# A change to a kernel

A Trainium2 kernel in raw Bass. Each change is traced through the code before it is run; then its result is given, and at the end why.

## The inputs

From the reference program:

~~~python
kernel_name = 'mk_macaron_d1_jaxref_r8_c68d62'
_drawn_inputs = setup_inputs
def setup_inputs(seed: int=0):
    np.random.seed(seed)
    _w = jnp.asarray
    def _L0_attn_setup():
        import jax, jax.numpy as jnp
        import numpy as np
        SHIFTS = (-32, -16, -4, -1, 1, 4, 16, 32)
        LN_EPS = 1e-05
        key = jax.random.key(seed)
        k_x, k_g, k_v, k_gm, k_bt = jax.random.split(key, 5)
        B, L, D = (4, 512, 128)
        n = len(SHIFTS) + 1
        scale = 1.0 / np.sqrt(D)
        x = jax.random.normal(k_x, (B, L, D), dtype=jnp.float32)
        gate_W = jax.random.normal(k_g, (n * D, D), dtype=jnp.float32) * scale
        value_W = jax.random.normal(k_v, (D, D), dtype=jnp.float32) * scale
        gamma = jnp.ones((D,), dtype=jnp.float32)
        beta = jnp.zeros((D,), dtype=jnp.float32)
        return {'x': x, 'gate_W': gate_W, 'value_W': value_W, 'gamma': gamma, 'beta': beta}
    _L0_attn_in = _L0_attn_setup()
    def _L0_ffn_setup():
        import jax, jax.numpy as jnp
        import numpy as np
        HIDDEN = 128
        NUM_EXPERTS = 8
        TOP_K = 2
        key = jax.random.key(seed)
        k_x, k_r, k_w1, k_w2 = jax.random.split(key, 4)
        x = jax.random.normal(k_x, (4, 256, HIDDEN), dtype=jnp.float32)
        router_w = jax.random.normal(k_r, (NUM_EXPERTS, HIDDEN), dtype=jnp.float32) * HIDDEN ** (-0.5)
        w1 = jax.random.normal(k_w1, (NUM_EXPERTS, HIDDEN, 2 * HIDDEN), dtype=jnp.float32) * HIDDEN ** (-0.5)
        w2 = jax.random.normal(k_w2, (NUM_EXPERTS, 2 * HIDDEN, HIDDEN), dtype=jnp.float32) * (2 * HIDDEN) ** (-0.5)
        return {'x': x, 'router_w': router_w, 'w1': w1, 'w2': w2}
    _L0_ffn_in = _L0_ffn_setup()
    _d = {'L0_attn_x': _L0_attn_in['x'], 'L0_attn_gate_W': _L0_attn_in['gate_W'], 'L0_attn_value_W': _L0_attn_in['value_W'], 'L0_attn_gamma': _L0_attn_in['gamma'], 'L0_attn_beta': _L0_attn_in['beta'], 'L0_ffn_router_w': _L0_ffn_in['router_w'], 'L0_ffn_w1': _L0_ffn_in['w1'], 'L0_ffn_w2': _L0_ffn_in['w2']}
    _x0 = _d['L0_attn_x']
    _d['L0_attn_x'] = jax.random.normal(jax.random.fold_in(jax.random.key(seed), 1), (4, 1024, 128), dtype=_x0.dtype)
    del _x0
    return _d
def setup_inputs(seed=0):
    import zlib
    import numpy as np
    out = dict(_drawn_inputs(seed))
    spreads = {'L0_attn_gamma': (1.0, 0.2), 'L0_attn_beta': (0.0, 0.1)}
    factors = {}
    for name, (base, spread) in spreads.items():
        noise = np.random.default_rng([zlib.crc32(name.encode()), seed]).standard_normal(out[name].shape)
        drawn = base * np.exp(spread * noise) if base else spread * noise
        out[name] = jnp.asarray(drawn.astype(out[name].dtype))
    for name, factor in factors.items():
        out[name] = (out[name] * factor).astype(out[name].dtype)
    return out
~~~

## The kernel

This version passes the check below. Parts that the changes do not touch are left out, as marked.

~~~python
from contextlib import ExitStack
import concourse.bass as bass
from concourse import mybir
F32 = mybir.dt.float32
I32 = mybir.dt.int32
U32 = mybir.dt.uint32
ALU = mybir.AluOpType
ACT = mybir.ActivationFunctionType
AX_X = mybir.AxisListType.X
P = 128
SHIFTS = (0, -32, -16, -4, -1, 1, 4, 16, 32)
LN_EPS = 1e-05
BELOW_ALL = -3.0e38
GUESS = float(0x5F3759DF)
def macaron_program(nc, x_in, gate_W, value_W, gamma, beta, router_w, w1, w2, out):
    BATCH, SEQ, D = x_in.shape
    E, _, FF = w1.shape
    FH = FF // P
    NS = len(SHIFTS)
    U = NS + 1
    HALO = max(SHIFTS)
    TPS = SEQ // P
    HALF = SEQ // 2
    HT = TPS // 2
    TOPK = 2
    TILES = TOPK * TPS + E - 1
    PAIRS = (TILES + 1) // 2
    NSEG = 2 * BATCH
    NG = (NSEG - 1) * PAIRS
    NDENSE = 2 * E
    CHUNKS = 4
    CT = 2 * PAIRS // CHUNKS
    NU, NTB, NY, NTH, NW = 4, 2, 4, 6, 4
    GROUPS = 4
    TG = TPS // GROUPS
    RING = 4
    assert D == P and FH == 2 and TPS == E == 8 and PAIRS % CHUNKS == 0 and PAIRS % NY == 0
    ROUTER_IN = {0: 1, 5: 2, 11: 3}
    RANK_IN = {1: 1, 7: 2, 13: 3}
    MIXW_ROUNDS = (range(0, 4), range(4, 8), range(8, U))
    MIXW_IN = {8: 0, 9: 1, 10: 2}
    ROUTED = {2: (4, 5, 8), 4: (5, 2, 4), 5: (6, 2, 4), 6: (7, 3, 5)}
    NORM2_AT = {(1, 3): 0, (2, 10): 1, (3, 10): 2, (4, 10): 3}
    MIXED_AT = {(1, 11): 0, (3, 8): 1, (4, 8): 2, (5, 8): 3}
    UNITS_AT = {0: {(1, 3): 2, (1, 4): 3, (1, 5): 3, (1, 6): 3, (1, 7): 3, (1, 8): 3, (1, 9): 3}}
    for s in range(1, BATCH):
        UNITS_AT[s] = {(s + 1, 10): 4, (s + 1, 11): 4, **{(s + 2, q): 2 for q in range(6)}}
    LOAD_AT = {(2, 1): 3, (3, 2): 4, (4, 9): 5, (5, 9): 6, (6, 9): 7}
    MOVES = [("to", 1), ("to", 2), ("to", 3), ("from", 1), ("to", 4), ("from", 2)]
    for n in range(5, NSEG):
        MOVES += [("from", n - 2), ("to", n)]
    MOVES += [("from", NSEG - 2), ("from", NSEG - 1)]
    def units_at(n, q):
        for s, at in UNITS_AT.items():
            if (n, q) in at:
                before = sum(c for k, c in at.items() if k < (n, q))
                return s, range(before, before + at[n, q])
        return 0, range(0)
    def pair_of(n, q):
        return (n - 1) * PAIRS + q
    def place_of(G):
        return G // PAIRS + 1, G % PAIRS
    def use_of(n):
        return (n - 1) // 2
    def seq_of(n):
        return n % BATCH
    def tiles_of(pair):
        return 2 if pair % PAIRS < PAIRS - 1 or TILES % 2 == 0 else 1
    x_tiles = x_in.rearrange("b s d -> (b s) d").rearrange("(n p) d -> p n d", p=P)
    out_tiles = out.rearrange("b s d -> (b s) d").rearrange("(n p) d -> p n d", p=P)
    rows = TILES * P
    xs = [nc.dram_tensor(f"xs{k}", (rows, D), F32, kind="Internal").ap() for k in range(2)]
    ys = [nc.dram_tensor(f"ys{k}", (rows, D), F32, kind="Internal").ap() for k in range(2)]
    xs_tiles = [a.rearrange("(n p) d -> p n d", p=P) for a in xs]
    ys_tiles = [a.rearrange("(n p) d -> p n d", p=P) for a in ys]
    with ExitStack() as ctx:
        def sb(name, shape, dt=F32):
            return ctx.enter_context(nc.sbuf_tensor(name, shape, dt))
        def psum(name, shape):
            return ctx.enter_context(nc.psum_tensor(name, shape, F32))
        def sem(name):
            return ctx.enter_context(nc.semaphore(name))
        x_res = sb("x_res", [P, BATCH * TPS, D])
        w1d = sb("w1d", [P, E, FF])
        w2s = sb("w2s", [P, E, FF])
        w1s = sb("w1s", [P, NW, 2, FF])
        mix_raw = sb("mix_raw", [P, U, D])
        mixT = sb("mixT", [P, U, P])
# ... lines 89 to 102 left out
        xd = sb("xd", [P, 2, HALF])
        hd = sb("hd", [P, 2, FH, HALF])
        w_all = sb("w_all", [P, 2, E, TPS])
        xn2 = sb("xn2", [P, TPS, D])
        xm = sb("xm", [P, 2, HALF])
        xg = sb("xg", [P, 2, 2 * PAIRS, D])
        xT = sb("xT", [P, 2, 2 * P])
        hT = sb("hT", [P, 2, 2, FH, P])
        y = sb("y", [P, NY, 2, D])
        g = sb("g", [P, TOPK, TPS, D])
        th = sb("th", [P, NTH, SEQ])
        prod = sb("prod", [P, 2, SEQ])
        acc = sb("acc", [P, SEQ])
# ... lines 116 to 127 left out
        incl = sb("incl", [P, E, TPS])
        full = sb("full", [P, E, TPS])
        need = sb("need", [P, 3, E])
        place = sb("place", [P, E, TPS])
        where = sb("where", [P, TOPK, E, TPS])
        slot_f = sb("slot_f", [P, TOPK, TPS])
        slot = sb("slot", [P, RING, TOPK, TPS], U32)
        wk = sb("wk", [P, RING, TOPK, TPS])
        past = sb("past", [1, 2 * PAIRS, E])
        of_tile = sb("of_tile", [1, 2 * PAIRS])
        expert = sb("expert", [1, RING, 2 * PAIRS], I32)
        ps_u = psum("ps_u", [P, NU, 512])
        ps_d = psum("ps_d", [P, 512])
        ps_t = psum("ps_t", [P, NTB, 512])
        ps_r = psum("ps_r", [P, 512])
        logits = ps_r[:, 0:TPS * E].rearrange("p (j e) -> p j e", e=E)
        ranks = ps_r[:, 64:128].rearrange("p (e j) -> p e j", e=E)
        totals = ps_r[:, 128:192]
        s_x = [sem(f"x_in_{b}") for b in range(BATCH)]
        s_w, s_rt, s_mixw, s_gb = (sem(f"{k}_in") for k in ("weights", "router", "mix_weights", "gamma_beta"))
        s_zeros, s_xs0 = sem("zeros_ready"), [sem(f"xs_cleared_{k}") for k in range(2)]
        s_clear, s_ident, s_const = sem("consts_cleared"), sem("ident_ready"), sem("dve_consts_ready")
        s_turned, s_tevac = sem("turned"), sem("turned_copied")
        s_u, s_uread = sem("product_ready"), sem("product_read")
        s_dense, s_dread = sem("dense_down_done"), sem("dense_added")
        s_w1d = sem("w1_dense_in")
        s_w1 = [sem(f"w1_in_{k}") for k in range(NW)]
        s_down, s_yread = sem("down_done"), sem("y_copied")
        s_ystore = [sem(f"y_stored_{r}") for r in range(NY)]
        s_xg = [[sem(f"rows_in_{k}_{c}") for c in range(CHUNKS)] for k in range(2)]
        s_scat = [sem(f"rows_scattered_{k}") for k in range(2)]
        s_gath = [sem(f"rows_gathered_{k}") for k in range(GROUPS)]
        s_link = sem("dve_link")
        s_xn, s_lgt, s_gap, s_tanh = sem("xn_ready"), sem("logits_ready"), sem("gap_ready"), sem("tanh_ready")
        s_cnt, s_rank, s_slot, s_exp = sem("choice_ready"), sem("ranks_ready"), sem("slots_ready"), sem("experts_ready")
        s_comb, s_xn2 = sem("combined"), sem("xn2_ready")
        s_gate, s_mixed, s_omix = sem("gate_used"), sem("mixed_ready"), sem("mix_added")
        s_out = sem("out_stored")
        def x_seq(b):
            return x_res[:, b * TPS:(b + 1) * TPS, :]
        def turn_uses():
            keys = [("router", 0), ("route", 0, 0), ("route", 0, 1)]
            for i in range(NDENSE):
                if i in ROUTER_IN:
                    keys += [("route", ROUTER_IN[i], k) for k in range(2)]
                if i in MIXW_IN:
                    keys.append(("mixw", MIXW_IN[i]))
            for n in range(1, NSEG):
                keys += [("x", pair_of(n, 0)), ("x", pair_of(n, 1))]
                for q in range(PAIRS):
                    if q + 2 < PAIRS:
                        keys.append(("x", pair_of(n, q + 2)))
                    if (n, q) in MIXED_AT:
                        keys += [("mixed", MIXED_AT[n, q], k) for k in range(2)]
                    if (n, q) in NORM2_AT:
                        keys += [("norm2", NORM2_AT[n, q], k) for k in range(2)]
                    if n in ROUTED and q == ROUTED[n][1]:
                        keys += [("route", ROUTED[n][0], k) for k in range(2)]
            return {key: i for i, key in enumerate(keys)}
        def product_uses():
            keys = [("dense", i, k) for i in range(NDENSE) for k in range(FH)]
            for n in range(1, NSEG):
                keys.append(("up", pair_of(n, 0)))
                for q in range(PAIRS):
                    if q + 1 < PAIRS:
                        keys.append(("up", pair_of(n, q + 1)))
                    s, units = units_at(n, q)
                    keys += [("mix", s, i) for i in units]
            return {key: i for i, key in enumerate(keys)}
        def w1_loads(G):
            return 16 * sum(tiles_of(g) for g in range(G % NW, G + 1, NW))
# ... lines 199 to 202 left out
        def _(sp):
            def clear(k):
                for c in range(0, TILES, 4):
                    w = min(4, TILES - c)
                    sp.dma_start(xs_tiles[k][:, c:c + w, :],
                                 zeros[:, 0:w * D].rearrange("p (n d) -> p n d", d=D)).then_inc(s_xs0[k], 16)
            def load_x(b):
                sp.dma_start(x_seq(b), x_tiles[:, b * TPS:(b + 1) * TPS, :]).then_inc(s_x[b], 16)
            load_x(0)
            sp.dma_start(rt_raw[:], router_w).then_inc(s_rt, 16)
            load_x(1)
            sp.dma_start(w1d[:], w1.rearrange("e d f -> d e f")).then_inc(s_w1d, 16)
            for k in range(FH):
                sp.dma_start(w2s[:, :, k * D:(k + 1) * D],
                             w2.rearrange("e (k p) d -> p k e d", p=P)[:, k, :, :]).then_inc(s_w, 16)
            sp.wait_ge(s_zeros, 1)
            clear(1)
            load_x(2)
            clear(0)
            load_x(3)
            sp.dma_start(mix_raw[:, 0:1, :], value_W.rearrange("(u e) d -> e u d", e=P)).then_inc(s_mixw, 16)
            sp.dma_start(mix_raw[:, 1:U, :], gate_W.rearrange("(u e) d -> e u d", e=P)).then_inc(s_mixw, 16)
            sp.dma_start(gamma_b[:], gamma.rearrange("(a d) -> a d", a=1).partition_broadcast(P)).then_inc(s_gb, 16)
            sp.dma_start(beta_b[:], beta.rearrange("(a d) -> a d", a=1).partition_broadcast(P)).then_inc(s_gb, 16)
            def load_rows(n):
                sp.wait_ge(s_scat[n % 2], 16 * TOPK * TPS * (use_of(n) + 1))
                if n >= 3:
                    sp.wait_ge(s_turned, turn_at["x", pair_of(n - 2, PAIRS - 1)] + 1)
                for c in range(CHUNKS):
                    w = slice(c * CT, min((c + 1) * CT, TILES))
                    sp.dma_start(xg[:, n % 2, w, :], xs_tiles[n % 2][:, w, :]).then_inc(s_xg[n % 2][c], 16)
            def load_w1(G):
                n, q = place_of(G)
                if q == 0:
                    sp.wait_ge(s_exp, n)
                if G >= NW:
                    sp.wait_ge(s_u, product_at["up", G - NW] + 1)
                for t in range(tiles_of(G)):
                    e = sp.value_load(expert[0:1, n % RING, 2 * q + t:2 * q + t + 1], min_val=0, max_val=E - 1)
                    sp.dma_start(w1s[:, G % NW, t, :], w1[bass.ds(e, 1), :, :].rearrange("a d f -> d (a f)")).then_inc(s_w1[G % NW], 16)
            def store_y(G):
                n, q = place_of(G)
                if n >= 3 and q == 0:
                    for k in range(GROUPS):
                        sp.wait_ge(s_gath[k], 16 * TOPK * TG * (n - 2))
                sp.wait_ge(s_yread, G + 1)
                t = tiles_of(G)
                sp.dma_start(ys_tiles[n % 2][:, 2 * q:2 * q + t, :], y[:, G % NY, 0:t, :]).then_inc(s_ystore[G % NY], 16)
            def store_out(n):
                for k in range(GROUPS):
                    sp.wait_ge(s_comb, (n - 1) * GROUPS + k + 1)
                    w = slice(seq_of(n) * TPS + k * TG, seq_of(n) * TPS + (k + 1) * TG)
                    sp.dma_start(out_tiles[:, w, :], x_res[:, w, :]).then_inc(s_out, 16)
            for G in range(NW):
                load_w1(G)
            load_rows(1)
            load_rows(2)
            for n in range(1, NSEG):
                for q in range(PAIRS):
                    if (n, q) in LOAD_AT:
                        load_rows(LOAD_AT[n, q])
                    if pair_of(n, q) + NW < NG:
                        load_w1(pair_of(n, q) + NW)
                    store_y(pair_of(n, q))
                if n - 1 >= BATCH:
                    store_out(n - 1)
            store_out(NSEG - 1)
            sp.wait_ge(s_out, 16 * GROUPS * BATCH)
        @block.tensor
        def _(pe):
            held = {}
            def turn_bank(key):
                n = turn_at[key]
                if n >= NTB:
                    pe.wait_ge(s_tevac, n - NTB + 1)
                return ps_t[:, n % NTB, :]
            def product_bank(key):
                n = product_at[key]
                if n >= NU:
                    pe.wait_ge(s_uread, n - NU + 1)
                return ps_u[:, n % NU, :]
            def turn_rows(G):
                n, q = place_of(G)
                pe.wait_ge(s_xg[n % 2][2 * q // CT], 16 * (use_of(n) + 1))
                if q == 0:
                    pe.wait_ge(s_exp, n)
                held[G] = [pe.value_load(expert[0:1, n % RING, 2 * q + t:2 * q + t + 1], min_val=0, max_val=E - 1)
                           for t in range(tiles_of(G))]
                bank = turn_bank(("x", G))
                for t in range(tiles_of(G)):
                    i = pe.transpose(bank[:, t * P:(t + 1) * P], xg[:, n % 2, 2 * q + t, :], ident[:])
                i.then_inc(s_turned, 1)
            def up(G):
                pe.wait_ge(s_tevac, turn_at["x", G] + 1)
                pe.wait_ge(s_w1[G % NW], w1_loads(G))
                bank = product_bank(("up", G))
                for t in range(tiles_of(G)):
                    for k in range(FH):
                        c = (t * FH + k) * P
                        i = pe.matmul(bank[:, c:c + P], w1s[:, G % NW, t, k * P:(k + 1) * P],
                                      xT[:, G % 2, t * P:(t + 1) * P], start=True, stop=True)
                i.then_inc(s_u, 1)
            def down(G):
                pe.wait_ge(s_uread, product_at["up", G] + 1)
                if G:
                    pe.wait_ge(s_yread, G)
                else:
                    pe.wait_ge(s_dread, NDENSE)
                for t in range(tiles_of(G)):
                    for k in range(FH):
                        i = pe.matmul(ps_d[:, t * D:(t + 1) * D], hT[:, G % 2, t, k, :],
                                      w2s[:, bass.ds(held[G][t], 1), k * D:(k + 1) * D],
                                      start=(k == 0), stop=(k == FH - 1))
                i.then_inc(s_down, 1)
                del held[G]
            def turn_norm(n):
                for k in range(2):
                    pe.wait_ge(s_xn, 2 * n + k + 1)
                    bank = turn_bank(("route", n, k))
                    for j in range(HT):
                        i = pe.transpose(bank[:, j * P:(j + 1) * P], xn[:, n % 2, k * HT + j, :], ident[:])
                    i.then_inc(s_turned, 1)
            def router(n):
                if n:
                    pe.wait_ge(s_cnt, n)
                src = xnT if n else xd
                for k in range(2):
                    pe.wait_ge(s_tevac, turn_at["route", n, k] + 1)
                    for j in range(HT):
                        i = pe.matmul(logits[:, k * HT + j, :], src[:, k, j * P:(j + 1) * P], rtT[:], start=True, stop=True)
                i.then_inc(s_lgt, 1)
            def rank(n):
                pe.wait_ge(s_cnt, n + 1)
                if n > 1:
                    pe.wait_ge(s_slot, n - 1)
                m = m_cnt[:].rearrange("p e j -> p (e j)")
                pe.matmul(ranks, later[:], m, start=True, stop=True)
                pe.matmul(totals, ones[:], m, start=True, stop=True).then_inc(s_rank, 1)
            def turn_mix_weights(r):
                if r == 0:
                    pe.wait_ge(s_mixw, 32)
                bank = turn_bank(("mixw", r))
                for k, u in enumerate(MIXW_ROUNDS[r]):
                    i = pe.transpose(bank[:, k * P:(k + 1) * P], mix_raw[:, u, :], ident[:])
                i.then_inc(s_turned, 1)
            def turn_norm2(s):
                for k in range(2):
                    pe.wait_ge(s_xn2, 2 * s + k + 1)
                    bank = turn_bank(("norm2", s, k))
                    for j in range(HT):
                        i = pe.transpose(bank[:, j * P:(j + 1) * P], xn2[:, k * HT + j, :], ident[:])
                    i.then_inc(s_turned, 1)
            def mix_unit(s, i):
                u, k = divmod(i, 2)
                pe.wait_ge(s_tevac, turn_at["norm2", s, k] + 1)
                bank = product_bank(("mix", s, i))
                pe.matmul(bank, mixT[:, u, :], xm[:, k, :], start=True, stop=True).then_inc(s_u, 1)
            def turn_mixed(s):
                pe.wait_ge(s_mixed, s + 1)
                for k in range(2):
                    bank = turn_bank(("mixed", s, k))
                    for j in range(HT):
                        c = (k * HT + j) * P
                        i = pe.transpose(bank[:, j * P:(j + 1) * P], acc[:, c:c + P], ident[:])
                    i.then_inc(s_turned, 1)
            pe.wait_ge(s_ident, 1)
            pe.wait_ge(s_rt, 16)
            pe.transpose(turn_bank(("router", 0))[:, 0:E], rt_raw[:], ident[0:E, 0:E]).then_inc(s_turned, 1)
            def dense_up(i):
                half, e = divmod(i, E)
                if i == 0:
                    pe.wait_ge(s_w1d, 16)
                for k in range(FH):
                    bank = product_bank(("dense", i, k))
                    pe.matmul(bank, w1d[:, e, k * P:(k + 1) * P], xd[:, half, :], start=True, stop=True).then_inc(s_u, 1)
            def dense_down(i):
                half, e = divmod(i, E)
                pe.wait_ge(s_uread, product_at["dense", i, FH - 1] + 1)
                if i:
                    pe.wait_ge(s_dread, i)
                else:
                    pe.wait_ge(s_w, 16 * FH)
                for j in range(HT):
                    for k in range(FH):
                        t = pe.matmul(ps_d[:, j * D:(j + 1) * D], hd[:, i % 2, k, j * P:(j + 1) * P],
                                      w2s[:, e, k * D:(k + 1) * D], start=(k == 0), stop=(k == FH - 1))
                t.then_inc(s_dense, 1)
            turn_norm(0)
            router(0)
            dense_up(0)
            for i in range(NDENSE):
                if i + 1 < NDENSE:
                    dense_up(i + 1)
                dense_down(i)
                if i in ROUTER_IN:
                    turn_norm(ROUTER_IN[i])
                    router(ROUTER_IN[i])
                if i in MIXW_IN:
                    turn_mix_weights(MIXW_IN[i])
                if i in RANK_IN:
                    rank(RANK_IN[i])
            for n in range(1, NSEG):
                turn_rows(pair_of(n, 0))
                turn_rows(pair_of(n, 1))
                up(pair_of(n, 0))
                for q in range(PAIRS):
                    G = pair_of(n, q)
# ... lines 410 to 413 left out
                    if q:
                        down(G - 1)
                    if (n, q) in MIXED_AT:
                        turn_mixed(MIXED_AT[n, q])
                    if (n, q) in NORM2_AT:
                        turn_norm2(NORM2_AT[n, q])
                    if n in ROUTED and q == ROUTED[n][1]:
                        turn_norm(ROUTED[n][0])
                        router(ROUTED[n][0])
                    s, units = units_at(n, q)
                    for i in units:
                        mix_unit(s, i)
                    if n in ROUTED and q == ROUTED[n][2]:
                        rank(ROUTED[n][0])
                down(pair_of(n, PAIRS - 1))
        @block.scalar
        def _(act):
            def copy_turned(key, dst, bank):
                act.wait_ge(s_turned, turn_at[key] + 1)
                act.activation(dst, bank, ACT.Copy).then_inc(s_tevac, 1)
            def bank_of(key):
                return ps_t[:, turn_at[key] % NTB, :]
            def copy_rows(G):
                key, w = ("x", G), tiles_of(G) * P
                if G >= 2:
                    act.wait_ge(s_u, product_at["up", G - 2] + 1)
                copy_turned(key, xT[:, G % 2, 0:w], bank_of(key)[:, 0:w])
            def gelu(G):
                n, w = product_at["up", G], tiles_of(G)
                act.wait_ge(s_u, n + 1)
                if G >= 2:
                    act.wait_ge(s_down, G - 1)
                act.activation(hT[:, G % 2, 0:w, :, :], ps_u[:, n % NU, 0:w * FF], ACT.Gelu).then_inc(s_uread, 1)
            def copy_y(G):
                w = tiles_of(G)
                act.wait_ge(s_down, G + 1)
                if G >= NY:
                    act.wait_ge(s_ystore[G % NY], 16 * (G // NY))
                act.activation(y[:, G % NY, 0:w, :], ps_d[:, 0:w * D], ACT.Copy).then_inc(s_yread, 1)
            def copy_norm(n):
                for k in range(2):
                    if n and k == 0:
                        act.wait_ge(s_lgt, n)
                    copy_turned(("route", n, k), (xnT if n else xd)[:, k, :], bank_of(("route", n, k)))
            def gap_tanh(n):
                act.wait_ge(s_gap, n + 1)
                act.activation(top[:, 5, :], top[:, 4, :], ACT.Tanh, scale=0.5).then_inc(s_tanh, 1)
            def copy_norm2(s):
                for k in range(2):
                    if s and k == 0:
                        act.wait_ge(s_u, product_at["mix", s - 1, 2 * U - 1] + 1)
                    copy_turned(("norm2", s, k), xm[:, k, :], bank_of(("norm2", s, k)))
            def copy_mixed(s):
                for k in range(2):
                    if s and k == 0:
                        act.wait_ge(s_omix, s)
                    copy_turned(("mixed", s, k), o_mix[:, k * HT:(k + 1) * HT, :], bank_of(("mixed", s, k)))
            def unit(s, i):
                u, k = divmod(i, 2)
                n = product_at["mix", s, i]
                act.wait_ge(s_u, n + 1)
                bank = ps_u[:, n % NU, :]
                if u == 0:
                    if s and k == 0:
                        act.wait_ge(s_gate, NS * s)
                    c = HALO + k * HALF
                    act.activation(v_pad[:, c:c + HALF], bank, ACT.Copy)
                    if k == 0:
                        act.activation(v_pad[:, HALO + SEQ:], bank[:, 0:HALO], ACT.Copy).then_inc(s_uread, 1)
                    else:
                        act.activation(v_pad[:, 0:HALO], bank[:, HALF - HALO:], ACT.Copy).then_inc(s_uread, 1)
                    return
                used = NS * s + u - 1 - NTH
                if used >= 0 and k == 0:
                    act.wait_ge(s_gate, used + 1)
                act.activation(th[:, (NS * s + u - 1) % NTH, k * HALF:(k + 1) * HALF], bank, ACT.Tanh,
                               scale=0.5).then_inc(s_uread, 1)
            copy_turned(("router", 0), rtT[:], bank_of(("router", 0))[:, 0:E])
            def dense_gelu(i):
                for k in range(FH):
                    n = product_at["dense", i, k]
                    act.wait_ge(s_u, n + 1)
                    if i >= 2 and k == 0:
                        act.wait_ge(s_dense, i - 1)
                    act.activation(hd[:, i % 2, k, :], ps_u[:, n % NU, :], ACT.Gelu).then_inc(s_uread, 1)
            copy_norm(0)
            dense_gelu(0)
# ... lines 501 to 512 left out
            for n in range(1, NSEG):
# ... lines 514 to 516 left out
                for q in range(PAIRS):
                    G = pair_of(n, q)
# ... lines 519 to 537 left out
        def _(dve):
            links = 0
            def link(t):
                nonlocal links
                links += 1
                t.then_inc(s_link, 1)
                dve.wait_ge(s_link, links)
            def norm_stats(w, src, eps):
                for j in range(TPS):
                    t = dve.bn_stats(stats[:, w, j, :], src[:, j, :])
                link(t)
                for j in range(TPS):
                    t = dve.bn_aggr(mv[:, w, j, :], stats[:, w, j, :])
                link(t)
                inv_std(w, eps)
            def inv_std(w, eps):
                r, sq = rstd[:, w, :], newton[:, 0, :]
                dve.tensor_scalar(newton[:, 1, :], mv[:, w, :, 1], -0.5, -0.5 * eps, ALU.mult, ALU.add)
                link(dve.tensor_scalar(veps[:], mv[:, w, :, 1], eps, None, ALU.add))
                link(dve.tensor_scalar(r.bitcast(I32), veps[:].bitcast(I32), -0.5, GUESS, ALU.mult, ALU.add))
                for _ in range(3):
                    link(dve.tensor_tensor(sq, r, r, ALU.mult))
                    link(dve.tensor_tensor(sq, sq, newton[:, 1, :], ALU.mult))
                    link(dve.scalar_tensor_tensor(r, sq, 1.5, r, ALU.add, ALU.mult))
            def norm_apply(w, src, dst, ready):
                for j in range(TPS):
                    t = dve.tensor_scalar(dst[:, j, :], src[:, j, :], mv[:, w, j, 0:1], rstd[:, w, j:j + 1],
                                          ALU.subtract, ALU.mult)
                    if j % HT == HT - 1:
                        t.then_inc(ready, 1)
            def norm(n):
                b = seq_of(n)
                if n < BATCH:
                    dve.wait_ge(s_x[b], 16)
                norm_stats(0, x_seq(b), LN_EPS)
                if n == 2:
                    dve.wait_ge(s_turned, turn_at["route", 0, 1] + 1)
                elif n > 2:
                    dve.wait_ge(s_scat[n % 2], 16 * TOPK * TPS * use_of(n))
                norm_apply(0, x_seq(b), xn[:, n % 2, :, :], s_xn)
            def spread_e(ap):
                return ap.unsqueeze(2).broadcast_to([P, TPS, E])
            def choose(n):
                v1, r1, v2, r2, gap = (top[:, k, :] for k in range(5))
                k1, lg2, k2 = (pick[:, k, :, :] for k in range(3))
                s1, s2 = (chosen[:, k, :, :].rearrange("p e j -> p j e") for k in range(TOPK))
                by_e = order[:].unsqueeze(1).broadcast_to([P, TPS, E])
                dve.wait_ge(s_lgt, n + 1)
                link(dve.tensor_reduce(v1, logits, AX_X, ALU.max))
                link(dve.tensor_tensor(k1, logits, spread_e(v1), ALU.is_equal))
                link(dve.tensor_tensor(k1, k1, by_e, ALU.mult))
                link(dve.tensor_reduce(r1, k1, AX_X, ALU.max))
                link(dve.tensor_tensor(s1, k1, spread_e(r1), ALU.is_equal))
                link(dve.scalar_tensor_tensor(lg2, s1, BELOW_ALL, logits, ALU.mult, ALU.add))
                link(dve.tensor_reduce(v2, lg2, AX_X, ALU.max))
                if n:
                    dve.wait_ge(s_tanh, n)
                dve.tensor_tensor(gap, v1, v2, ALU.subtract).then_inc(s_gap, 1)
                link(dve.tensor_tensor(k2, lg2, spread_e(v2), ALU.is_equal))
                link(dve.tensor_tensor(k2, k2, by_e, ALU.mult))
                link(dve.tensor_reduce(r2, k2, AX_X, ALU.max))
                link(dve.tensor_tensor(s2, k2, spread_e(r2), ALU.is_equal))
                dve.tensor_tensor(m_cnt[:], chosen[:, 0, :, :], chosen[:, 1, :, :], ALU.add).then_inc(s_cnt, 1)
            def places(n):
                rows_, tiles_, ends = (need[:, k, :] for k in range(3))
                dve.wait_ge(s_rank, n)
                link(dve.tensor_tensor_scan(incl[:].rearrange("p e j -> p (e j)"), carry[:].rearrange("p e j -> p (e j)"),
                                            totals, 0.0, ALU.mult, ALU.add))
                last = incl[:, :, TPS - 1:TPS].broadcast_to([P, E, TPS])
                link(dve.tensor_tensor(full[:], last, bounds[:].unsqueeze(1).broadcast_to([P, E, TPS]), ALU.is_gt))
                link(dve.tensor_reduce(tiles_, full[:], AX_X, ALU.add))
                link(dve.tensor_tensor_scan(ends, ones[:, 0:E], tiles_, 0.0, ALU.mult, ALU.add))
                link(dve.tensor_tensor(rows_, ends, tiles_, ALU.subtract))
                link(dve.scalar_tensor_tensor(place[:], rows_.unsqueeze(2).broadcast_to([P, E, TPS]), float(P), incl[:],
                                              ALU.mult, ALU.add))
                link(dve.tensor_tensor(place[:], place[:], ranks, ALU.add))
                link(dve.tensor_tensor(where[:], chosen[:], place[:].unsqueeze(1).broadcast_to([P, TOPK, E, TPS]), ALU.mult))
                link(dve.tensor_reduce(slot_f[:], where[:].rearrange("p k e j -> p k j e"), AX_X, ALU.add))
                dve.tensor_copy(slot[:, n % RING, :, :], slot_f[:]).then_inc(s_slot, 1)
                link(dve.tensor_tensor(past[:], need[0:1, 2, :].unsqueeze(1).broadcast_to([1, 2 * PAIRS, E]),
                                       tile_no[:].unsqueeze(2).broadcast_to([1, 2 * PAIRS, E]), ALU.is_le))
                link(dve.tensor_reduce(of_tile[:], past[:], AX_X, ALU.add))
                if n > RING:
                    dve.wait_ge(s_turned, turn_at["x", pair_of(n - RING, PAIRS - 1)] + 1)
                dve.tensor_scalar(expert[:, n % RING, :], of_tile[:], float(E - 1), None, ALU.min).then_inc(s_exp, 1)
                weigh(n)
            def weigh(n):
                dve.wait_ge(s_tanh, n + 1)
                dve.tensor_scalar(wk[:, n % RING, 0, :], top[:, 5, :], 0.25, 0.25, ALU.mult, ALU.add)
                link(dve.tensor_scalar(wk[:, n % RING, 1, :], top[:, 5, :], -0.25, 0.25, ALU.mult, ALU.add))
            def weigh_all():
                by_e = [wk[:, 0, k, :].unsqueeze(1).broadcast_to([P, E, TPS]) for k in range(TOPK)]
                dve.tensor_tensor(w_all[:, 0, :, :], chosen[:, 0, :, :], by_e[0], ALU.mult)
                link(dve.tensor_tensor(w_all[:, 1, :, :], chosen[:, 1, :, :], by_e[1], ALU.mult))
                link(dve.tensor_tensor(w_all[:, 0, :, :], w_all[:, 0, :, :], w_all[:, 1, :, :], ALU.add))
            def dense_add(i):
                half, e = divmod(i, E)
                dve.wait_ge(s_dense, i + 1)
                if i:
                    dve.wait_ge(s_dread, i)
                for j in range(HT):
                    xt = x_res[:, half * HT + j, :]
                    t = dve.scalar_tensor_tensor(xt, ps_d[:, j * D:(j + 1) * D], w_all[:, 0, e, half * HT + j:half * HT + j + 1],
                                                 xt, ALU.mult, ALU.add)
                t.then_inc(s_dread, 1)
            def combine(n, k):
                dve.wait_ge(s_gath[k], 16 * TOPK * TG * n)
                for a in range(TOPK):
                    for j in range(k * TG, (k + 1) * TG):
                        xt = x_res[:, seq_of(n) * TPS + j, :]
                        t = dve.scalar_tensor_tensor(xt, g[:, a, j, :], wk[:, n % RING, a, j:j + 1], xt, ALU.mult, ALU.add)
                    if a == 0:
                        link(t)
                t.then_inc(s_comb, 1)
            def combine_all(n):
                for k in range(GROUPS):
                    combine(n, k)
            def norm2(s):
                if s:
                    dve.wait_ge(s_comb, GROUPS * s)
                else:
                    dve.wait_ge(s_dread, NDENSE)
                norm_stats(1, x_seq(s), LN_EPS)
                if s:
                    dve.wait_ge(s_turned, turn_at["norm2", s - 1, 1] + 1)
                norm_apply(1, x_seq(s), xn2[:], s_xn2)
            def gate(s, u):
                dve.wait_ge(s_uread, product_at["mix", s, 2 * u + 1] + 1)
                if u == 1 and s:
                    dve.wait_ge(s_turned, turn_at["mixed", s - 1, 1] + 1)
                vs = v_pad[:, HALO + SHIFTS[u - 1]:HALO + SHIFTS[u - 1] + SEQ]
                t = th[:, (NS * s + u - 1) % NTH, :]
                to = acc[:] if u == 1 else prod[:, u % 2, :]
                dve.scalar_tensor_tensor(to, t, 1.0, vs, ALU.add, ALU.mult).then_inc(s_gate, 1)
                if u > 1:
                    dve.wait_ge(s_gate, NS * s + u)
                    t = dve.tensor_tensor(acc[:], acc[:], prod[:, u % 2, :], ALU.add)
                    if u < NS:
                        link(t)
                    else:
                        t.then_inc(s_mixed, 1)
            def out_stats(s):
                dve.wait_ge(s_tevac, turn_at["mixed", s, 1] + 1)
                norm_stats(2, o_mix, 4 * LN_EPS)
            def out_add(s):
                for j in range(TPS):
                    t = dve.scalar_tensor_tensor(z_mix[:, j, :], o_mix[:, j, :], mv[:, 2, j, 0:1], gamma_b[:],
                                                 ALU.subtract, ALU.mult)
                if s == 0:
                    dve.wait_ge(s_gb, 32)
                link(dve.tensor_tensor(x_seq(s), x_seq(s), beta_b[:].unsqueeze(1).broadcast_to([P, TPS, D]), ALU.add))
                for j in range(TPS):
                    xt = x_res[:, s * TPS + j, :]
                    t = dve.scalar_tensor_tensor(xt, z_mix[:, j, :], rstd[:, 2, j:j + 1], xt, ALU.mult, ALU.add)
                t.then_inc(s_omix, 1)
                dve.wait_ge(s_omix, s + 1)
# ... lines 694 to 698 left out
                dve.memset(tile_no[:, i:i + 1], float(i))
            dve.memset(carry[:, :, 1:], 1.0)
            dve.memset(carry[:, :, 0:1], 0.0)
            dve.memset(ones[:], 1.0).then_inc(s_const, 1)
            dve.wait_ge(s_const, 1)
            norm(0)
            norm(1)
            choose(0)
            weigh(0)
            weigh_all()
            for i in range(NDENSE):
                dense_add(i)
                if i == 0:
                    choose(1)
                if i == 1:
                    places(1)
                if i == 3:
                    norm(2)
                if i == 6:
                    choose(2)
                if i == 8:
                    places(2)
                if i == 9:
                    norm(3)
                if i == 12:
                    choose(3)
                if i == 14:
                    places(3)
            norm2(0)
            for u in range(1, U):
                gate(0, u)
            out_stats(0)
            out_add(0)
            norm(4)
            choose(4)
            places(4)
            combine_all(1)
            norm2(1)
            gate(1, 1)
            gate(1, 2)
            for u in range(3, U):
                gate(1, u)
            combine_all(2)
            norm2(2)
            out_stats(1)
            out_add(1)
            gate(2, 1)
            gate(2, 2)
            norm(5)
            gate(2, 3)
            gate(2, 4)
            choose(5)
            gate(2, 5)
            places(5)
            for u in range(6, U):
                gate(2, u)
            combine_all(3)
            norm2(3)
            out_stats(2)
            out_add(2)
            gate(3, 1)
            gate(3, 2)
            norm(6)
            gate(3, 3)
            gate(3, 4)
            choose(6)
            gate(3, 5)
            places(6)
            for u in range(6, U):
                gate(3, u)
            combine_all(4)
            out_stats(3)
            out_add(3)
            norm(7)
            choose(7)
            places(7)
            combine_all(5)
            combine_all(6)
            combine_all(7)
        @block.gpsimd
        def _(pool):
            def scatter(n):
                pool.wait_ge(s_slot, n)
                if n < 3:
                    pool.wait_ge(s_xs0[n % 2], 16 * -(-TILES // 4))
                else:
                    for c in range(CHUNKS):
                        pool.wait_ge(s_xg[n % 2][c], 16 * use_of(n))
                for j in range(TPS):
                    for k in range(TOPK):
                        pool.indirect_dma_start(
                            out=xs[n % 2], out_offset=bass.IndirectOffsetOnAxis(ap=slot[:, n % RING, k, j:j + 1], axis=0),
                            in_=xn[:, n % 2, j, :], in_offset=None).then_inc(s_scat[n % 2], 16)
            def gather(n):
                for r in range(NY):
                    pool.wait_ge(s_ystore[r], 16 * n * (PAIRS // NY))
                for c in range(GROUPS):
                    if n > 1:
                        pool.wait_ge(s_comb, (n - 2) * GROUPS + c + 1)
                    for j in range(c * TG, (c + 1) * TG):
                        for k in range(TOPK):
                            pool.indirect_dma_start(
                                out=g[:, k, j, :], out_offset=None, in_=ys[n % 2],
                                in_offset=bass.IndirectOffsetOnAxis(ap=slot[:, n % RING, k, j:j + 1], axis=0),
                            ).then_inc(s_gath[c], 16)
            pool.memset(ident[:], 0.0)
            pool.memset(later[:], -1.0).then_inc(s_clear, 1)
# ... lines 806 to 810 left out
            for way, n in MOVES:
                if way == "to":
                    scatter(n)
                else:
                    gather(n)
_INS = ['L0_attn_x', 'L0_attn_gate_W', 'L0_attn_value_W', 'L0_attn_gamma', 'L0_attn_beta', 'L0_ffn_router_w', 'L0_ffn_w1', 'L0_ffn_w2']
def kernel(**inputs):
# ... lines 818 to 823 left out
    for name in _INS:
        a = _np.ascontiguousarray(inputs[name])
        arrays[f"in_{name}_dram"] = a
        args.append(nc.dram_tensor(f"in_{name}_dram", a.shape, _mybir.dt.from_np(a.dtype), kind="ExternalInput").ap())
    shape = arrays["in_L0_attn_x_dram"].shape
    args.append(nc.dram_tensor("out_0_dram", shape, _mybir.dt.float32, kind="ExternalOutput").ap())
# ... lines 830 to 833 left out
~~~

## The check

Each version is built for the chip and then run in the instruction-level simulator with its race detector on. The run must end, and the outputs must be finite and agree with the reference within bounds. A version can fail by a data race, a semaphore race, a deadlock, NaN or inf, wrong values, a read of memory that it has not written, or a refusal by the build. The simulator fills memory that was never written with NaN and refuses most reads of bytes that still belong to an earlier tile.

## Change 1, to the kernel above

~~~diff
--- before.py
+++ after.py
@@ -28,24 +28,25 @@
     NSEG = 2 * BATCH
     NG = (NSEG - 1) * PAIRS
     NDENSE = 2 * E
-    CHUNKS = 4
+    CHUNKS = 2
     CT = 2 * PAIRS // CHUNKS
-    NU, NTB, NY, NTH, NW = 4, 2, 4, 6, 4
+    NU, ND, NTB, NY, NTH, NW = 3, 2, 2, 4, 6, 4
     GROUPS = 4
     TG = TPS // GROUPS
     RING = 4
     assert D == P and FH == 2 and TPS == E == 8 and PAIRS % CHUNKS == 0 and PAIRS % NY == 0
-    ROUTER_IN = {0: 1, 5: 2, 11: 3}
-    RANK_IN = {1: 1, 7: 2, 13: 3}
+    ROUTER_IN = {0: 1, 6: 2}
+    RANK_IN = {2: 1, 9: 2}
     MIXW_ROUNDS = (range(0, 4), range(4, 8), range(8, U))
     MIXW_IN = {8: 0, 9: 1, 10: 2}
-    ROUTED = {2: (4, 5, 8), 4: (5, 2, 4), 5: (6, 2, 4), 6: (7, 3, 5)}
-    NORM2_AT = {(1, 3): 0, (2, 10): 1, (3, 10): 2, (4, 10): 3}
-    MIXED_AT = {(1, 11): 0, (3, 8): 1, (4, 8): 2, (5, 8): 3}
+    ROUTED = {1: (3, 9, 11), 2: (4, 6, 9), 4: (5, 2, 4), 5: (6, 2, 4), 6: (7, 3, 5)}
+    NORM2_AT = {(1, 3): 0, (3, 5): 1, (3, 11): 2, (4, 10): 3}
+    MIXED_AT = {(2, 2): 0, (4, 0): 1, (4, 9): 2, (5, 8): 3}
     UNITS_AT = {0: {(1, 3): 2, (1, 4): 3, (1, 5): 3, (1, 6): 3, (1, 7): 3, (1, 8): 3, (1, 9): 3}}
-    for s in range(1, BATCH):
-        UNITS_AT[s] = {(s + 1, 10): 4, (s + 1, 11): 4, **{(s + 2, q): 2 for q in range(6)}}
-    LOAD_AT = {(2, 1): 3, (3, 2): 4, (4, 9): 5, (5, 9): 6, (6, 9): 7}
+    UNITS_AT[1] = {(3, 5): 2, (3, 6): 3, (3, 7): 3, (3, 8): 3, (3, 9): 3, (3, 10): 3, (3, 11): 3}
+    UNITS_AT[2] = {(4, 0): 4, (4, 1): 3, (4, 2): 3, (4, 3): 2, (4, 4): 2, (4, 5): 2, (4, 6): 2, (4, 7): 2}
+    UNITS_AT[3] = {(4, 10): 4, (4, 11): 4, **{(5, q): 2 for q in range(6)}}
+    LOAD_AT = {(2, 2): 3, (3, 2): 4, (4, 9): 5, (5, 9): 6, (6, 9): 7}
     MOVES = [("to", 1), ("to", 2), ("to", 3), ("from", 1), ("to", 4), ("from", 2)]
     for n in range(5, NSEG):
         MOVES += [("from", n - 2), ("to", n)]
@@ -137,9 +138,10 @@
         of_tile = sb("of_tile", [1, 2 * PAIRS])
         expert = sb("expert", [1, RING, 2 * PAIRS], I32)
         ps_u = psum("ps_u", [P, NU, 512])
-        ps_d = psum("ps_d", [P, 512])
+        ps_d = psum("ps_d", [P, ND, 512])
         ps_t = psum("ps_t", [P, NTB, 512])
         ps_r = psum("ps_r", [P, 512])
+        y_tiles = y[:].rearrange("p g t d -> p (g t) d")
         logits = ps_r[:, 0:TPS * E].rearrange("p (j e) -> p j e", e=E)
         ranks = ps_r[:, 64:128].rearrange("p (e j) -> p e j", e=E)
         totals = ps_r[:, 128:192]
@@ -153,7 +155,7 @@
         s_w1d = sem("w1_dense_in")
         s_w1 = [sem(f"w1_in_{k}") for k in range(NW)]
         s_down, s_yread = sem("down_done"), sem("y_copied")
-        s_ystore = [sem(f"y_stored_{r}") for r in range(NY)]
+        s_ystore = [sem(f"y_stored_{r}") for r in range(NY // 2)]
         s_xg = [[sem(f"rows_in_{k}_{c}") for c in range(CHUNKS)] for k in range(2)]
         s_scat = [sem(f"rows_scattered_{k}") for k in range(2)]
         s_gath = [sem(f"rows_gathered_{k}") for k in range(GROUPS)]
@@ -245,9 +247,9 @@
                 if n >= 3 and q == 0:
                     for k in range(GROUPS):
                         sp.wait_ge(s_gath[k], 16 * TOPK * TG * (n - 2))
-                sp.wait_ge(s_yread, G + 1)
-                t = tiles_of(G)
-                sp.dma_start(ys_tiles[n % 2][:, 2 * q:2 * q + t, :], y[:, G % NY, 0:t, :]).then_inc(s_ystore[G % NY], 16)
+                sp.wait_ge(s_yread, G + 2)
+                t, r = 2 + tiles_of(G + 1), G % NY // 2
+                sp.dma_start(ys_tiles[n % 2][:, 2 * q:2 * q + t, :], y_tiles[:, 4 * r:4 * r + t, :]).then_inc(s_ystore[r], 16)
             def store_out(n):
                 for k in range(GROUPS):
                     sp.wait_ge(s_comb, (n - 1) * GROUPS + k + 1)
@@ -263,7 +265,8 @@
                         load_rows(LOAD_AT[n, q])
                     if pair_of(n, q) + NW < NG:
                         load_w1(pair_of(n, q) + NW)
-                    store_y(pair_of(n, q))
+                    if q % 2:
+                        store_y(pair_of(n, q - 1))
                 if n - 1 >= BATCH:
                     store_out(n - 1)
             store_out(NSEG - 1)
@@ -304,13 +307,13 @@
                 i.then_inc(s_u, 1)
             def down(G):
                 pe.wait_ge(s_uread, product_at["up", G] + 1)
-                if G:
-                    pe.wait_ge(s_yread, G)
+                if G >= ND:
+                    pe.wait_ge(s_yread, G - ND + 1)
                 else:
                     pe.wait_ge(s_dread, NDENSE)
                 for t in range(tiles_of(G)):
                     for k in range(FH):
-                        i = pe.matmul(ps_d[:, t * D:(t + 1) * D], hT[:, G % 2, t, k, :],
+                        i = pe.matmul(ps_d[:, G % ND, t * D:(t + 1) * D], hT[:, G % 2, t, k, :],
                                       w2s[:, bass.ds(held[G][t], 1), k * D:(k + 1) * D],
                                       start=(k == 0), stop=(k == FH - 1))
                 i.then_inc(s_down, 1)
@@ -378,13 +381,13 @@
             def dense_down(i):
                 half, e = divmod(i, E)
                 pe.wait_ge(s_uread, product_at["dense", i, FH - 1] + 1)
-                if i:
-                    pe.wait_ge(s_dread, i)
-                else:
+                if i >= ND:
+                    pe.wait_ge(s_dread, i - ND + 1)
+                elif i == 0:
                     pe.wait_ge(s_w, 16 * FH)
                 for j in range(HT):
                     for k in range(FH):
-                        t = pe.matmul(ps_d[:, j * D:(j + 1) * D], hd[:, i % 2, k, j * P:(j + 1) * P],
+                        t = pe.matmul(ps_d[:, i % ND, j * D:(j + 1) * D], hd[:, i % 2, k, j * P:(j + 1) * P],
                                       w2s[:, e, k * D:(k + 1) * D], start=(k == 0), stop=(k == FH - 1))
                 t.then_inc(s_dense, 1)
             turn_norm(0)
@@ -448,8 +451,8 @@
                 w = tiles_of(G)
                 act.wait_ge(s_down, G + 1)
                 if G >= NY:
-                    act.wait_ge(s_ystore[G % NY], 16 * (G // NY))
-                act.activation(y[:, G % NY, 0:w, :], ps_d[:, 0:w * D], ACT.Copy).then_inc(s_yread, 1)
+                    act.wait_ge(s_ystore[G % NY // 2], 16 * (G // NY))
+                act.activation(y[:, G % NY, 0:w, :], ps_d[:, G % ND, 0:w * D], ACT.Copy).then_inc(s_yread, 1)
             def copy_norm(n):
                 for k in range(2):
                     if n and k == 0:
@@ -637,7 +640,7 @@
                     dve.wait_ge(s_dread, i)
                 for j in range(HT):
                     xt = x_res[:, half * HT + j, :]
-                    t = dve.scalar_tensor_tensor(xt, ps_d[:, j * D:(j + 1) * D], w_all[:, 0, e, half * HT + j:half * HT + j + 1],
+                    t = dve.scalar_tensor_tensor(xt, ps_d[:, i % ND, j * D:(j + 1) * D], w_all[:, 0, e, half * HT + j:half * HT + j + 1],
                                                  xt, ALU.mult, ALU.add)
                 t.then_inc(s_dread, 1)
             def combine(n, k):
@@ -708,25 +711,25 @@
             weigh_all()
             for i in range(NDENSE):
                 dense_add(i)
-                if i == 0:
+                if i == 1:
                     choose(1)
-                if i == 1:
+                if i == 2:
                     places(1)
-                if i == 3:
+                if i == 4:
                     norm(2)
-                if i == 6:
+                if i == 8:
                     choose(2)
-                if i == 8:
+                if i == 10:
                     places(2)
-                if i == 9:
-                    norm(3)
-                if i == 12:
-                    choose(3)
-                if i == 14:
-                    places(3)
             norm2(0)
-            for u in range(1, U):
+            norm(3)
+            for u in range(1, 7):
                 gate(0, u)
+            choose(3)
+            gate(0, 7)
+            gate(0, 8)
+            places(3)
+            gate(0, 9)
             out_stats(0)
             out_add(0)
             norm(4)
@@ -734,23 +737,20 @@
             places(4)
             combine_all(1)
             norm2(1)
-            gate(1, 1)
-            gate(1, 2)
-            for u in range(3, U):
+            for u in range(1, U):
                 gate(1, u)
             combine_all(2)
             norm2(2)
             out_stats(1)
             out_add(1)
+            norm(5)
             gate(2, 1)
             gate(2, 2)
-            norm(5)
             gate(2, 3)
+            choose(5)
             gate(2, 4)
-            choose(5)
-            gate(2, 5)
             places(5)
-            for u in range(6, U):
+            for u in range(5, U):
                 gate(2, u)
             combine_all(3)
             norm2(3)
@@ -790,7 +790,7 @@
                             out=xs[n % 2], out_offset=bass.IndirectOffsetOnAxis(ap=slot[:, n % RING, k, j:j + 1], axis=0),
                             in_=xn[:, n % 2, j, :], in_offset=None).then_inc(s_scat[n % 2], 16)
             def gather(n):
-                for r in range(NY):
+                for r in range(NY // 2):
                     pool.wait_ge(s_ystore[r], 16 * n * (PAIRS // NY))
                 for c in range(GROUPS):
                     if n > 1:
~~~

### Trace

1. The diff, hunk by hunk.
 - Constants: CHUNKS 4 to 2 (CT = 24 // 2 = 12). NU 4 to 3, NTB stays 2, new ND = 2.
 - Schedules: ROUTER_IN, RANK_IN, ROUTED, NORM2_AT, MIXED_AT and UNITS_AT get new places, which set PE order; LOAD_AT gets a new place too, which sets SP order.
 - `ps_d` becomes [P, ND, 512]; `y_tiles` is a new view of `y`.
 - `s_ystore` shrinks to two semaphores.
 - `store_y` stores two pairs per DMA, called at odd q.
 - `down`, `dense_down`, `copy_y`, `dense_add` index `ps_d` by G or i mod ND, and the waits before the two matmul writers are loosened.
 - The DVE order changes: dense-loop places, norm(3)/choose(3)/places(3) among gates of s=0, all gates of s=1 in one loop, norm(5)/choose(5)/places(5) moved.
 - `gather` waits on two `s_ystore` semaphores.

2. PSUM space. TILES = 16 + 8 - 1 = 23 and PAIRS = 12. Banks: `ps_u` 3, `ps_d` 2, `ps_t` 2, `ps_r` 1, total 8. The Trainium skill (PSUM) gives 8 banks of 2 KiB per partition, so the total fits exactly.

3. CHUNKS. `load_rows` moves tiles 0:12 and 12:23. `turn_rows` waits on chunk `2 * q // CT`: q = 0 and 5 give 0, q = 6 and 11 give 1. Tile 2*5+1 = 11 lies in chunk 0, tile 12 in chunk 1. `scatter` loops over both chunks. The chunk waits match.

4. Does the two-slot `ps_d` order both directions? `dense_down(2)` writes slot 0 after `s_dread` >= 1, which is `dense_add(0)` finished; `dense_down(15)` waits for 14, which is `dense_add(13)`. For i = 1 the slot is fresh. `down(0)` and `down(1)` wait for `s_dread` >= 16, and `down(2)` waits for `s_yread` >= 1, `copy_y(0)`. The readers wait for `s_dense` i + 1 and `s_down` G + 1. `ps_d` is ordered.

5. Are the paired y stores counted correctly? At q = 1, `store_y(0)` waits for `s_yread` 2 and stores four tiles from `y_tiles[0:4]`, slots 0 and 1. At q = 11, G = 10 gives r = 1, t = 2 + 1 = 3, tiles 4:7 to tiles 20:23 of `ys_tiles`; the unwritten half-slot is not read. `copy_y(4)` waits for `s_ystore[0]` >= 16, the store of pairs 0 and 1; `copy_y(83)` waits for `s_ystore[1]` >= 16 * 20. Each segment posts three stores per semaphore, and `gather(n)` asks 16 * n * 3. `ystore` closes on these numbers. PAIRS even keeps each store inside one segment.

6. Is the dense phase able to advance? PE does `router(1)` after `dense_down(0)`; `norm(1)` and `choose(0)` precede the dense adds on DVE. `choose(1)` follows `dense_add(1)`; `rank(1)` follows `dense_down(2)`, which needs only `s_dread` 1. `norm(2)` follows `dense_add(4)`; `turn_norm(2)` follows `dense_down(6)`. `choose(2)` follows add 8; `rank(2)` follows down 9, and `places(2)` follows add 10, so the loop can run.

7. Segment 1, with `ROUTED[1] = (3, 9, 11)`. DVE does `norm2(0)`, `norm(3)`, gates 1 to 6, `choose(3)`. Gate 6 needs mix unit 13; counts 2+3+3+3+3 by (1,7) give units 0 to 13. PE at (1,9) does `turn_norm(3)`, `router(3)`, then units 17 to 19; `rank(3)` comes at (1,11). `choose(3)` needs only PE work up to the router. `places(3)` then feeds `scatter(3)`, and SP's `load_rows(3)` at (2,2) waits on that scatter. None of the waits in these steps needs PE work beyond (1,11); SP reaches `load_rows(3)` only behind `store_y(12)`, which needs `down(13)` of PE's trip (2,2), but that comes before PE's first `turn_rows` of segment 3. No cycle here on the printed lines; the ACT loop (519 to 537) is left out.

8. Segment 2. `turn_mixed(0)` at (2,2) waits for `gate(0, 9)`, whose unit 19 was issued at (1,9). `norm(4)` follows `out_add(0)`, `turn_norm(4)` is at (2,6) and `rank(4)` at (2,9), so DVE reaches `places(4)`, `combine_all(1)` and `norm2(1)`. `gather(1)` needs the segment-1 stores, the last of them issued at SP (1,11). `turn_norm2(1)` at (3,5) can be met.

9. Units of s = 1: (3,5) gives 0 and 1, (3,6) 2 to 4, (3,7) 5 to 7, (3,8) 8 to 10, (3,9) 11 to 13, (3,10) 14 to 16, (3,11) 17 to 19. The sum is 20 = 2U, so the count is right. The same trip (3,11) also carries `NORM2_AT` = 2. Which comes first on PE? The loop prints
 `if (n, q) in NORM2_AT: turn_norm2(NORM2_AT[n, q])`
 and only afterwards `for i in units: mix_unit(s, i)`. So PE meets `turn_norm2(2)` before units 17, 18, 19.

10. What does `turn_norm2(2)` need? `pe.wait_ge(s_xn2, 2 * s + k + 1)` with s = 2, k = 0 asks for 5. `norm_apply` increments at j = 3 and j = 7, two per `norm2`. After `norm2(0)` and `norm2(1)` the value is 4; the fifth comes only from `norm2(2)`.

11. Where is `norm2(2)` on DVE? The order is `norm2(1)`, then `for u in range(1, U): gate(1, u)`, then `combine_all(2)`, then `norm2(2)`. With U = 10 the last gate is `gate(1, 9)`, which begins with `dve.wait_ge(s_uread, product_at["mix", s, 2 * u + 1] + 1)`, unit 19 of s = 1. `gate(1, 9)` therefore needs unit 19 computed and evacuated by ACT.

12. The cycle: PE at (3,11) waits for `s_xn2` 5; DVE cannot reach `norm2(2)` until it passes `gate(1, 9)`; that gate waits for unit 19; unit 19 is behind PE's wait in PE's own stream. Could another increment reach the gate's `s_uread` count? The only later `ps_u` products are behind the same PE wait, and ACT waits for `s_u` per product, so no evacuation can overcount. The hidden PE lines 410 to 413 come before `down(G - 1)` in the trip, and `turn_uses` and `product_uses` also put no mix unit of (3,11) ahead. `gate(1, 8)` needs unit 17, so DVE actually stops there already.

13. Was this pairing safe earlier? The older table finished the s = 1 units at (3,5) and turned norm2(2) at (3,10), five trips later. The new table put both in one trip, in the losing order. Three product banks would let units 17 to 19 be issued without further evacuation, but PE does not reach them.

14. Remaining tables. `NORM2_AT` (4,10) for s = 3 starts its units in that same trip after the turn, and the s = 2 units (4+3+3+2*5 = 20) end at (4,7), with `norm2(3)` after them. This place has no such cycle.

15. Weighing. Steps 2 to 8 found no earlier failure on the printed lines. The cycle of steps 9 to 12 depends on program order alone, so it holds on every schedule. The run is expected to stop in segment 3, with PE in `turn_norm2(2)` and DVE in `gate(1, 8)`: a deadlock.

Verdict before the run: it deadlocks (chance of passing: 3 in 100).

### Result

The version deadlocked.

~~~text
DeadlockException: Deadlock detected!
simulate(): machine quiescent with 7 timeline(s) still parked — deadlock:
  Core 0: PE waits for DVE, DVE waits for ACT, ACT waits for PE.
  Core 0: PE is stuck at I-5129 (EventSemaphore, just before kernel.py:356): xn2_ready (Sem149) is 4 and must be >= 5. DVE I-10261 (TensorScalarPtr, kernel.py:567) would add 1, but comes 53 instructions after I-10183, where DVE is stuck; 3 more instructions would add to it.
  Core 0: DVE is stuck at I-10183 (TensorScalarPtr, kernel.py:674): product_read (Sem117) is 105 and must be >= 106. ACT I-8687 (Activation, kernel.py:492) would add 1, but comes 3 instructions after I-8682, where ACT is stuck; 90 more instructions would add to it.
  Core 0: ACT is stuck at I-8682 (EventSemaphore, just before kernel.py:436): product_ready (Sem116) is 105 and must be >= 108. PE I-5142 (Matmult, kernel.py:362) would add 1, but comes 11 instructions after I-5129, where PE is stuck; 90 more instructions would add to it.
  Core 0: PL is stuck at I-11339 (EventSemaphore, just before kernel.py:800): y_stored_1 (Sem128) is 128 and must be >= 144. SP I-1248 (DMACopy, kernel.py:252) would add 16, but SP is stuck at it; 12 more instructions would add to it.
  Core 0: SP is stuck at I-1248 (DMACopy, kernel.py:252): y_copied (Sem126) is 35 and must be >= 36. ACT I-8695 (Activation, kernel.py:455) would add 1, but comes 8 instructions after I-8682, where ACT is stuck; 48 more instructions would add to it.
~~~

## Trying a fix

Steps 9 to 12 found this: `xn2_ready` 4 of 5 is `turn_norm2(2)`, `product_read` 105 of 106 is `gate(1, 8)`. ACT adds one edge: `copy_norm2(2)` needs 108, unit 19's product. All units of s = 1 must precede trip (3,11); moving them leaves `NORM2_AT` unchanged.

~~~diff
--- before.py
+++ after.py
@@ -44,5 +44,5 @@
     MIXED_AT = {(2, 2): 0, (4, 0): 1, (4, 9): 2, (5, 8): 3}
     UNITS_AT = {0: {(1, 3): 2, (1, 4): 3, (1, 5): 3, (1, 6): 3, (1, 7): 3, (1, 8): 3, (1, 9): 3}}
-    UNITS_AT[1] = {(3, 5): 2, (3, 6): 3, (3, 7): 3, (3, 8): 3, (3, 9): 3, (3, 10): 3, (3, 11): 3}
+    UNITS_AT[1] = {(3, 5): 2, (3, 6): 3, (3, 7): 3, (3, 8): 4, (3, 9): 4, (3, 10): 4}
     UNITS_AT[2] = {(4, 0): 4, (4, 1): 3, (4, 2): 3, (4, 3): 2, (4, 4): 2, (4, 5): 2, (4, 6): 2, (4, 7): 2}
     UNITS_AT[3] = {(4, 10): 4, (4, 11): 4, **{(5, q): 2 for q in range(6)}}
~~~

The counts sum to 20, so unit 19 is issued at (3,10) and both waits of (3,11) can be met; `gate(1, 9)` then lets DVE reach `norm2(2)`. Four units on three banks need ACT to evacuate within the trip, which it does in product order. Segments 4 to 7 have not run yet; their printed orders show no cycle, but the hidden ACT lines leave some risk. Chance of passing: 88 in 100.

The patched version passed the check.

The run confirms that the patched tables reach the end, with outputs in bounds; it was not run on a chip. The patch cures the fault: PE issues every unit feeding the gates of s = 1 before `turn_norm2(2)`. "All units of s = 1 must precede trip (3,11)" holds only while the turn stays there. Given up is the spread of units into (3,11). The try's statement that ACT evacuates in product order rested on left-out lines.

## Why change 1 failed

The rule is that an engine's stream keeps its order, so work issued behind a wait cannot feed it, even through other engines. It comes from the order of branches in PE's printed loop. Before the change, the last units of s = 1 and the turn of `norm2(2)` stood in different trips, units first. A chip would hang too: the Trainium skill on debugging hangs lists unsatisfiable semaphore waits as a cause.

The trace in hindsight. Steps 9 to 12 decided it, and the message bears out their PE and DVE waits. Steps 7 and 12 leaned on the left-out ACT loop and PE lines. The first result settles ACT's part in this trip: it was parked in `copy_norm2(2)` before evacuating unit 17. The trace did not name that edge, though PE's wait alone already blocks unit 17. `gather(2)` got through, since PL waits for 144 = 16 * 3 * 3, which is `gather(3)`. The patched version's pass agrees with step 14 that the turn at (4,10) has no such cycle.

To carry over. When a hand-written schedule table moves a step into a trip that also holds another step's work, read the order of the branches inside the trip, and check that the moved step's wait is not fed, directly or through other engines, by work that the same engine issues later, in that trip or in a later one.
